# A change to a kernel

A Trainium2 kernel in raw Bass. Each change is traced through the code before it is run; then its result is given, and at the end why.

## The inputs

From the reference program:

~~~python
kernel_name = 'mk_conv_preact_d4_conv_nchw96_45f794'
~~~

The reference program's inputs, by name, type and shape:

~~~text
x: float32 [2, 96, 48, 48]
L0_conv_in_proj_w: float32 [384, 96]
L0_conv_conv_w: float32 [192, 1, 3, 3]
L0_conv_conv_b: float32 [192]
L0_conv_x_proj_w: float32 [4, 38, 192]
L0_conv_dt_proj_w: float32 [4, 192, 6]
L0_conv_dt_proj_b: float32 [4, 192]
L0_conv_A_log: float32 [4, 192, 16]
L0_conv_Ds: float32 [4, 192]
L0_conv_ln_g: float32 [192]
L0_conv_ln_b: float32 [192]
L0_conv_c1_w: float32 [384, 192, 1, 1]
L0_conv_c1_b: float32 [384]
L0_conv_bn1_g: float32 [384]
L0_conv_bn1_b: float32 [384]
L0_conv_bn1_m: float32 [384]
L0_conv_bn1_v: float32 [384]
L0_conv_c2_w: float32 [384, 1, 3, 3]
L0_conv_c2_b: float32 [384]
L0_conv_bn2_g: float32 [384]
L0_conv_bn2_b: float32 [384]
L0_conv_bn2_m: float32 [384]
L0_conv_bn2_v: float32 [384]
L0_conv_c3_w: float32 [96, 384, 1, 1]
L0_conv_c3_b: float32 [96]
L0_conv_se1_w: float32 [48, 96]
L0_conv_se1_b: float32 [48]
L0_conv_se2_w: float32 [96, 48]
L0_conv_se2_b: float32 [96]
L1_conv_weight: float32 [96, 96, 96]
L1_conv_bias: float32 [96]
L1_conv_mask: float32 [96, 96, 96]
L2_conv_diff_metric: float32 [96, 2, 2]
L3_conv_conv0_w: float32 [32, 32, 3, 3]
L3_conv_conv0_b: float32 [32]
L3_conv_conv05_w: float32 [64, 64, 1, 1]
L3_conv_conv05_b: float32 [64]
L3_conv_conv1_w: float32 [64, 64, 1, 1]
L3_conv_conv1_b: float32 [64]
L3_conv_conv2_w: float32 [96, 96, 3, 3]
L3_conv_conv2_b: float32 [96]
L3_conv_alpha_w1: float32 [8, 32]
L3_conv_alpha_b1: float32 [8]
L3_conv_alpha_w2: float32 [1, 8]
L3_conv_alpha_b2: float32 [1]
L3_conv_gfreq_w1: float32 [8, 32]
L3_conv_gfreq_b1: float32 [8]
L3_conv_gfreq_w2: float32 [128, 8]
L3_conv_gfreq_b2: float32 [128]
L3_conv_gsp_w1: float32 [8, 32]
L3_conv_gsp_b1: float32 [8]
L3_conv_gsp_w2: float32 [64, 8]
L3_conv_gsp_b2: float32 [64]
L3_conv_gfft_w1: float32 [8, 32]
L3_conv_gfft_b1: float32 [8]
L3_conv_gfft_w2: float32 [128, 8]
L3_conv_gfft_b2: float32 [128]
~~~

## The kernel

This version passes the check below. Parts that the changes do not touch are left out, as marked.

~~~python
from contextlib import ExitStack
import math
import numpy as np
import concourse.bass as bass
from concourse import mybir
F32 = mybir.dt.float32
BF16 = mybir.dt.bfloat16
I32 = mybir.dt.int32
ALU = mybir.AluOpType
ACT = mybir.ActivationFunctionType
AX = mybir.AxisListType
B, C, H, W = 2, 96, 48, 48
L = H * W
E = 2 * C
T = B * E // 128
R, N = 6, 16
K = 4
CH = 8 * W
NC = L // CH
BANK = 512
SEG = 2 * CH
NSEG = L // SEG
# ... lines 23 to 42 left out
    def sb(name, shape, dt=F32):
        return ctx.enter_context(nc.sbuf_tensor(f"{tag}_{name}", shape, dt))
# ... lines 45 to 72 left out
def group_norm(nc, tag, X, ps, gavg, st, outs, edges=(), gain=None, eps=1e-5):
    with ExitStack() as ctx:
        sb, sem = space(nc, ctx, tag)
# ... lines 76 to 134 left out
def l0_project(nc, ps, XG, XI, Z, ident, w, ahead):
    with ExitStack() as ctx:
        sb, sem = space(nc, ctx, "l0p")
# ... lines 138 to 144 left out
        s_pad, s_mm, s_eva, s_evd, s_diag, s_sum, s_tap, s_z, s_ze, s_silu, s_ahead = map(
            sem, "pad mm eva evd diag sum tap z ze silu ahead".split())
# ... lines 147 to 159 left out
        def _(pe):
            def chunk(half, q, b0, done):
                t, c = divmod(q, NC)
                for lo, hi, w0, b in parts[t]:
                    mm = pe.matmul(ps[lo:hi, bank(b0)], w_in[:, half * E + w0:half * E + w0 + hi - lo],
# ... lines 165 to 172 left out
            for j in range(2 * T):
                t, half = divmod(j, 2)
                if not half:
# ... lines 176 to 178 left out
                for i in range(MM):
                    dy, dx = divmod(i, 3)
                    for c in range(HB):
                        y0 = 8 * (HB * half + c) + dy
# ... lines 183 to 190 left out
        def _(act):
# ... lines 192 to 195 left out
            for j in range(2 * T):
                t, half = divmod(j, 2)
# ... lines 198 to 202 left out
                cs = slice(half * HB * CH, (half + 1) * HB * CH)
# ... lines 204 to 206 left out
        def _(dve):
# ... lines 208 to 213 left out
            for j in range(2 * T):
                t, half = divmod(j, 2)
                r0 = half * HB * 8
# ... lines 217 to 233 left out
def l0_steps(nc, a, ps, XI, Z, d, w_bc, w_dt, w_up, al):
    with ExitStack() as ctx:
        sb, sem = space(nc, ctx, "l0s")
        NE, NW, ND = 3, 2, 4
        UN = L // SEG
        U = K * T * UN
        one, neg_col = sb("one", [128, 1]), sb("neg_col", [128, 1])
        na = sb("na", [128, K * T, 2 * N])
# ... lines 242 to 265 left out
        def place(i):
            g = i // UN
            return g, g // K, g % K, i % UN * SEG
# ... lines 269 to 271 left out
        def _(sp):
# ... lines 273 to 289 left out
            for i in range(U + 1):
                if i < U:
                    g, t, k, c0 = place(i)
                    sp.wait_ge(s_dl, i + 1)
                    sp.dma_start(d["dlt"][g, :, c0:c0 + SEG], dl[:, i % ND, :]).then_inc(s_dst[i % ND], 16)
                if i:
                    g, t, k, c0 = place(i - 1)
# ... lines 297 to 304 left out
            for i in range(ND):
                sp.wait_ge(s_dst[i], 16 * (U // ND))
                sp.wait_ge(s_vst[i], 16 * (U // ND))
# ... lines 308 to 311 left out
        def _(pe):
# ... lines 313 to 326 left out
            def x_unit(i):
                g, _, _, c0 = place(i)
# ... lines 329 to 341 left out
            for i in range(2, U):
# ... lines 343 to 347 left out
        def _(act):
# ... lines 349 to 379 left out
            for i in range(U + 1):
                if i < U:
# ... lines 382 to 393 left out
                if i < U:
# ... lines 395 to 411 left out
                        evacuate(q)
                for m in range(2):
                    if i == 3 + 5 * m:
                        cast_hi(m)
                    if i == 6 + 5 * m:
                        cast_mid(m)
        @block.vector
        def _(dve):
            dve.memset(neg_col[:, :], -1.0).then_inc(s_one, 1)
            dve.wait_ge(s_in, 16)
            for c in range(NC):
                dve.wait_ge(s_dt, c + 1)
                for k in range(2, K):
                    rows = slice(32 * k, 32 * k + 32)
                    ins = dve.tensor_scalar(scan_order(P, k)[rows, 8 * c:8 * c + 8, :],
                                            ps[rows, c * BANK:c * BANK + CH].rearrange("p (h w) -> p h w", w=W),
                                            one[rows, :], None, ALU.add)
                ins.then_inc(s_pd, 1)
            for i in range(U + 1):
                if i < U:
                    dve.wait_ge(s_e, i + 1)
                    if i >= ND:
                        dve.wait_ge(s_vv, i - ND + 1)
                        dve.wait_ge(s_dst[i % ND], 16 * (i // ND))
                    dve.scalar_tensor_tensor(dl[:, i % ND, :], ps[:, base(i):base(i) + SEG], 0.0, e[:, i % NE, :],
                                             ALU.max, ALU.add).then_inc(s_s, 1)
                if i:
                    ln = log(i - 1)
                    dve.wait_ge(s_ln, i)
                    dve.scalar_tensor_tensor(ln, u[:, (i - 1) % NW, :], 1.0, ln, ALU.add, ALU.add).then_inc(s_q, 1)
                    dve.wait_ge(s_q, i)
                    dve.wait_ge(s_s, i)
                    ds = dl[:, (i - 1) % ND, :]
                    dve.scalar_tensor_tensor(ds, ln, 0.0, ds, ALU.min, ALU.add).then_inc(s_dl, 1)
        @block.gpsimd
        def _(pool):
            def remainder(m):
                pool.wait_ge(s_hi, m + 1)
                if m:
                    pool.wait_ge(s_lo, m)
                pool.tensor_tensor(rest[:, :], bc[:, m, :], parts[:, 0, :], ALU.subtract).then_inc(s_rest, 1)
            def last_part(m):
                pool.wait_ge(s_mid, m + 1)
                pool.wait_ge(s_rest, m + 1)
                if m:
                    pool.wait_ge(s_part[2], 16 * 4)
                pool.tensor_tensor(parts[:, 2, :], rest[:, :], parts[:, 1, :], ALU.subtract).then_inc(s_lo, 1)
            def turned(t):
                if t:
                    pool.wait_ge(s_vv, t * K * UN)
                pool.tensor_copy(XT[:, :].rearrange("p (w h) -> p h w", h=H), by_image(XI[:, t, :])).then_inc(s_xt, 1)
            def negative_u(i):
                pool.wait_ge(s_e, i + 1)
                if i >= NW:
                    pool.wait_ge(s_q, i - NW + 1)
                pool.tensor_scalar(u[:, i % NW, :], e[:, i % NE, :], -1.0, -1.0, ALU.mult, ALU.add).then_inc(s_up, 1)
            turned(0)
            for i in range(U):
                if i == 0:
                    negative_u(1)
                elif by_pool(i + 1) and i + 1 < U:
                    negative_u(i + 1)
                g, t, k, c0 = place(i)
                if i in (2 * K * UN - 10, 3 * K * UN - 10):
                    turned(t)
                src = XT[:, :] if k >= 2 else XI[:, t, :]
                src = src[:, ::-1] if k % 2 else src
                if k >= 2:
                    pool.wait_ge(s_xt, t + 1)
                pool.wait_ge(s_dl, i + 1)
                if i >= ND:
                    pool.wait_ge(s_vst[i % ND], 16 * (i // ND))
                pool.tensor_tensor(vv[:, i % ND, :], src[:, c0:c0 + SEG], dl[:, i % ND, :], ALU.mult).then_inc(s_vv, 1)
                for m in range(2):
                    if i == 4 + 5 * m:
                        remainder(m)
                    if i == 7 + 5 * m:
                        last_part(m)
def l0_scan(nc, a, ps, ident, Y, d):
    with ExitStack() as ctx:
# ... lines 492 to 499 stand in the diff
        sel = sb("sel", [3 * B * N, 2, N * 128], BF16)
        na = sb("na", [128, 2, 2 * N])
        r = sb("r", [128, NR, SEG])
        h = sb("h", [128, N, SEG])
# ... lines 504 to 511 stand in the diff
        s_cb = [sem(f"cb{i}") for i in range(NCB // 2)]
        s_scan, s_ub, s_hv, s_hp, s_y, s_evac = map(sem, ("scan", "ub", "hv", "hp", "y", "evac"))
        s_ds, s_dsum = sem("ds"), sem("dsum")
        s_turn, s_vt, s_vb = sem("turn"), sem("vt"), sem("vb")
        s_own, s_shared, s_tanh, s_w, s_b, s_c, s_S, s_init = map(
            sem, ("own", "shared", "tanh", "w", "b", "c", "S", "init"))
        PB, PC, PY = 0, SEG, 3 * BANK
        PDA = (5 * BANK, 8 * BANK - SEG)
        MID = SEG - BANK
        block = ctx.enter_context(nc.Block())
# ... lines 522 to 528 stand in the diff
        def by_pool(j):
            return j not in with_c
        def dve_steps(j):
            return taken[j]
# ... lines 533 to 544 stand in the diff
        def pieces(at):
            cut = (at // BANK + 1) * BANK
            return ((at, cut), (cut, at + SEG))
        def so_far(u):
            t, k, c0 = place(u)
            return scan_order(Y[:, t, :], k)[:, c0 // W:(c0 + SEG) // W, :]
        def y_pieces(u):
            k, full = place(u)[1], BANK // W
            if k < 2:
                flat = Y[:, place(u)[0], ::-1] if k else Y[:, place(u)[0], :]
                c0 = place(u)[2]
                return [(PY, PY + BANK, flat[:, c0:c0 + BANK]), (PY + BANK, PY + SEG, flat[:, c0 + BANK:c0 + SEG])]
            rows, cut = so_far(u), BANK % W
            return [(PY, PY + full * W, rows[:, 0:full, :]),
                    (PY + full * W, PY + BANK, rows[:, full, 0:cut]),
                    (PY + BANK, PY + BANK + W - cut, rows[:, full, cut:W]),
                    (PY + BANK + W - cut, PY + SEG, rows[:, full + 1:SEG // W, :])]
        def own_part(e):
            return slice(0, BANK) if e % 2 == 0 else slice(MID, SEG)
        def shared_part(e):
            return slice(BANK, SEG) if e % 2 == 0 else slice(0, MID)
        b_all, c_all, y_all = (ps[:, o:o + SEG] for o in (PB, PC, PY))
        da = [ps[:, o:o + SEG] for o in PDA]
        @block.sync
        def _(sp):
            def loads(u):
                t, k, c0 = place(u)
                i = u % 2
                if u >= 2:
                    sp.wait_ge(s_scan, (u - 1) * N + 1)
                if u % (K * NSEG) == 0:
                    sp.dma_start(sel[:, t % 2, :], a["sel"][t]).then_inc(s_sel[t % 2], 16)
                sp.dma_start(dlt[:, i, :], d["dlt"][t * K + k, :, c0:c0 + SEG]).then_inc(s_in[i], 16)
                sp.dma_start(na[:, i, :], d["na"][t * K + k]).then_inc(s_in[i], 16)
                sp.dma_start(Bp[:, i, :], d["bc"][k, 0, :, c0:c0 + SEG]).then_inc(s_in[i], 16)
                sp.dma_start(v[:, i, :], d["v"][t * K + k, :, c0:c0 + SEG]).then_inc(s_in[i], 16)
                sp.dma_start(Cp[:, i, :], d["bc"][k, 1, :, c0:c0 + SEG]).then_inc(s_in[i], 16)
            loads(0)
            sp.dma_start(Ds[:, :, :], a["Ds"]).then_inc(s_ds, 16)
            for j in range(J):
                u, n = divmod(j, N)
                if by_pool(j) and pool_steps(j) % 2 == 0:
                    t, k, c0 = place(u)
                    p = pool_steps(j)
                    if p >= NCB:
                        sp.wait_ge(s_hp, p - NCB + 2)
                    for i in range(2):
                        sp.dma_start(cb[64 * i:64 * i + 64, p % NCB:p % NCB + 2, :],
                                     d["cf"][k, 2 * t + i, n:n + 2, c0:c0 + SEG].unsqueeze(0)
                                     .to_broadcast([64, 2, SEG])).then_inc(s_cb[p % NCB // 2], 16)
                if n == (0 if u == 0 else 2) and u + 1 < U:
                    loads(u + 1)
            for i in range(2):
                sp.wait_ge(s_in[i], 16 * NLOAD * U // 2)
                sp.wait_ge(s_sel[i], 16 * ((T + 1 - i) // 2))
            for i in range(NCB // 2):
                sp.wait_ge(s_cb[i], 32 * len(range(2 * i, pool_steps(J), NCB)))
        @block.tensor
        def _(pe):
            def spread(rows, at, j, done):
                i, n = (j // N) % 2, j % N
                t = j // (N * NSEG * K)
                for lo, hi in pieces(at):
                    mm = pe.matmul(ps[:, lo:hi], sel[:, t % 2, n * 128:(n + 1) * 128], rows[:, i, lo - at:hi - at],
                                   start=True, stop=True)
                mm.then_inc(done, 1)
            def b_rows(j):
                u = j // N
                if j % N == 0:
                    pe.wait_ge(s_in[u % 2], (u // 2 + 1) * (16 * NLOAD))
                    t = u // (K * NSEG)
                    pe.wait_ge(s_sel[t % 2], 16 * (t // 2 + 1))
                if j:
                    pe.wait_ge(s_ub, j)
                if j - AHEAD - 1 > 0:
                    pe.wait_ge(s_hv, dve_steps(j - AHEAD - 1))
# ... lines 621 to 628 stand in the diff
                mm.then_inc(s_b, 1)
            def turn(u, half):
                i, t = u % 2, u // (K * NSEG)
                at = 2 * BANK
                if half == 0:
# ... lines 634 to 643 stand in the diff
                    o = half * PART + 128 * q
                    mm = pe.matmul(ps[:, at + 128 * q:at + 128 * q + 128], v[:, i, o:o + 128], ident[:, :],
                                   start=True, stop=True)
                mm.then_inc(s_turn, 1)
            def c_rows(j):
                if j:
                    pe.wait_ge(s_hv, dve_steps(j))
                u, n = divmod(j, N)
                turned = 2 * (u if n < TURN[1] else min(u + 1, U - 1))
                if turned:
                    pe.wait_ge(s_vt, turned)
                pe.wait_ge(s_ub, min(j + AHEAD + 1, J))
                spread(Cp, PC, j, s_c)
            def add_y(j):
                u, n = divmod(j, N)
                if n == 0 and u:
                    pe.wait_ge(s_evac, u)
                if by_pool(j):
                    pe.wait_ge(s_hp, pool_steps(j) // 2 * 2 + 2)
                    hc = hcp[:, pool_steps(j) % NHP, :]
                else:
                    pe.wait_ge(s_hv, dve_steps(j) + 1)
                    hc = hcv[:, dve_steps(j) % NHV, :]
                for lo, hi in pieces(PY):
                    mm = pe.matmul(ps[:, lo:hi], ident[:, :], hc[:, lo - PY:hi - PY],
                                   start=(n == 0), stop=(n == N - 1))
                mm.then_inc(s_y, 1)
                if place(u)[1] and 4 <= n < 4 + len(y_pieces(u)):
                    lo, hi, src = y_pieces(u)[n - 4]
                    pe.matmul(ps[:, lo:hi], ident[:, :], src, start=False, stop=False)
            for j in range(AHEAD + 1):
                b_rows(j)
            for j in range(J + LATE):
                if j < J and j % N in TURN and j // N + 1 < U:
                    turn(j // N + 1, TURN.index(j % N))
                if j < J and not by_pool(j):
                    c_rows(j)
                if j + AHEAD + 1 < J:
                    b_rows(j + AHEAD + 1)
                if j >= LATE:
                    add_y(j - LATE)
        @block.vector
        def _(dve):
            dve.memset(floor[:, :], 0.5 * LOG_FLOOR).then_inc(s_init, 1)
            dve.wait_ge(s_ds, 16)
            dve.tensor_reduce(dsum[:, :], Ds[:, :, :], AX.X, ALU.add).then_inc(s_dsum, 1)
            def cumsum(u):
                i = u % 2
                dve.wait_ge(s_in[i], (u // 2 + 1) * (16 * NLOAD))
                if u % NSEG:
                    dve.wait_ge(s_S, u)
                    init = S[:, 1 - i, SEG - 1:SEG]
                else:
                    init = 0.0
                dve.tensor_tensor_scan(S[:, i, :], dlt[:, i, :], b_all, init, ALU.add, ALU.bypass
                                       ).then_inc(s_S, 1)
            def b_r(j):
                dve.wait_ge(s_tanh, j + 1)
                dve.wait_ge(s_b, j + 1)
                if j > AHEAD:
                    dve.wait_ge(s_c, dve_steps(j - AHEAD))
                rj = r[:, j % NR, :]
                dve.scalar_tensor_tensor(rj, rj, 1.0, b_all, ALU.add, ALU.mult).then_inc(s_ub, 1)
            def times_c(j):
                dve.wait_ge(s_scan, j + 1)
                dve.wait_ge(s_c, dve_steps(j) + 1)
                if dve_steps(j) >= NHV:
                    dve.wait_ge(s_y, with_c[dve_steps(j) - NHV] + 1)
                dve.tensor_tensor(hcv[:, dve_steps(j) % NHV, :], c_all, h[:, j % N, :], ALU.mult).then_inc(s_hv, 1)
            dve.wait_ge(s_b, 1)
            cumsum(0)
            for j in range(AHEAD):
                b_r(j)
            for j in range(J):
                u, n = divmod(j, N)
                if n == 10 and u + 1 < U:
                    dve.wait_ge(s_b, j + AHEAD + 1)
                    cumsum(u + 1)
                if j + AHEAD < J:
                    b_r(j + AHEAD)
                if j and not by_pool(j - 1):
                    times_c(j - 1)
                dve.wait_ge(s_own, j + 1)
                dve.wait_ge(s_shared, j + 1)
                if special(j):
                    dve.wait_ge(s_ub, j + 1)
                else:
                    dve.wait_ge(s_w, v_steps(j) + 1)
                init = h[:, n, SEG - 1:SEG] if u % NSEG else 0.0
                dve.tensor_tensor_scan(h[:, n, :], da[j % 2], r[:, j % NR, :], init, ALU.mult, ALU.add
                                       ).then_inc(s_scan, 1)
            if not by_pool(J - 1):
                times_c(J - 1)
        @block.gpsimd
        def _(pool):
            def times_v(j):
                if j % N == 0:
                    pool.wait_ge(s_in[(j // N) % 2], (j // N // 2 + 1) * (16 * NLOAD))
                pool.wait_ge(s_ub, j + 2)
                two = r[:, j % NR:j % NR + 2, :]
                pool.tensor_tensor(two, two, v[:, (j // N) % 2, :].unsqueeze(1).to_broadcast([128, 2, SEG]), ALU.mult
                                   ).then_inc(s_w, 2)
            def times_c(e):
                p = pool_steps(e)
                pool.wait_ge(s_scan, e + 2)
                pool.wait_ge(s_cb[p % NCB // 2], 32 * (p // NCB + 1))
                if p >= NHP:
                    pool.wait_ge(s_y, others[p - NHP + 1] + 1)
                pool.tensor_tensor(hcp[:, p % NHP:p % NHP + 2, :], cb[:, p % NCB:p % NCB + 2, :],
                                   h[:, e % N:e % N + 2, :], ALU.mult).then_inc(s_hp, 2)
            for j in range(0, J + AHEAD + 2, 2):
                if j < J and not special(j):
                    times_v(j)
                for e in (j - 5, j - 4):
                    if 0 <= e and e + 1 < J and by_pool(e) and pool_steps(e) % 2 == 0:
                        times_c(e)
        @block.scalar
        def _(act):
            act.wait_ge(s_init, 1)
            def store(u):
                t, k, _ = place(u)
                act.wait_ge(s_y, (u + 1) * N)
                if u:
                    act.wait_ge(s_evac, u)
                src = y_all.rearrange("p (r c) -> p r c", c=W)
                if k < K - 1:
                    act.activation(so_far(u), src, ACT.Copy).then_inc(s_evac, 1)
                else:
                    act.wait_ge(s_dsum, 1)
                    act.activation(so_far(u), src, ACT.Identity, scale=0.5, bias=dsum[:, t:t + 1]).then_inc(s_evac, 1)
            def decay(e, part, done):
                i, n = (e // N) % 2, e % N
                act.activation(da[e % 2][:, part], dlt[:, i, part], ACT.Exp, scale=na[:, i, n:n + 1]
                               ).then_inc(done, 1)
            def tanh(j):
                u, n, i = j // N, j % N, (j // N) % 2
                if n == 0:
                    act.wait_ge(s_in[i], (u // 2 + 1) * (16 * NLOAD))
                    act.wait_ge(s_S, u + 1)
                if j >= NR:
                    act.wait_ge(s_scan, j - NR + 1)
                act.activation(r[:, j % NR, :], S[:, i, :], ACT.Tanh, bias=floor[:, :],
# ... lines 786 to 808 stand in the diff
            decay(0, own_part(0), s_own)
            for j in range(J + LAG):
                u, n = j // N, j % N
                e = j - LAG
                if e >= 0:
                    if e:
                        act.wait_ge(s_scan, e)
                    decay(e, shared_part(e), s_shared)
                    if e + 1 < J:
                        if (e + 1) % N == 0:
                            act.wait_ge(s_in[(e + 1) // N % 2], ((e + 1) // N // 2 + 1) * (16 * NLOAD))
                        decay(e + 1, own_part(e + 1), s_own)
                if 0 < u < U:
                    scale(u, n)
                if n in EMPTY and u + 1 < U:
                    empty(u + 1, EMPTY.index(n))
                if n == FIRST and 0 < u < U:
                    store(u - 1)
                late = 0 < u < U and FIRST <= n < LAST
                if j < J and not late:
                    if 0 < u and n == LAST:
                        tanh(j - 1)
                    tanh(j)
                elif late and n > FIRST:
                    tanh(j - 1)
            store(U - 1)
            act.wait_ge(s_evac, U)
def l0_norm(nc, a, ps, Y, Z, d, ahead):
    with ExitStack() as ctx:
        sb, sem = space(nc, ctx, "l0n")
        yk = sb("yk", [128, 3, L])
        gb = sb("gb", [128, T, 2])
        avg = sb("avg", [128, 7, 128])
        rep = sb("rep", [128, 2, 128])
        iv = sb("iv", [128, T, L])
        sq = sb("sq", [128, 2, T, CH])
        var, root = sb("var", [128, CH]), sb("root", [128, 2, CH])
        s_in, s_dve, s_mean, s_yc, s_sq, s_var, s_eps, s_inv, s_root, s_rep, s_n, s_aff = map(
            sem, "in dve mean yc sq var eps inv root rep n aff".split())
        s_avg, s_z, s_ahead = sem("avg"), sem("z"), sem("ahead")
        NPC = 5
        wa, wb, ma, mb = (sb(n, [128, 2, NPC, C]) for n in ("wa", "wb", "ma", "mb"))
        s_pin, s_pout = ([sem(f"{n}{i}") for i in range(2)] for n in ("pin", "pout"))
        s_pair = sem("pair")
        CUT = [(o, min(o + NPC, PT)) for o in range(0, PT, NPC)]
        mix = [[(0, 0), (1, 1)], [(0, 2), (1, 3), (2, 4)], [(1, 5), (2, 6)]]
        ORDER = (1, 0, 2)
        block = ctx.enter_context(nc.Block())
        def bank(i):
            return slice(i * BANK, i * BANK + CH)
        def rep_bank(c, t):
            return bank(4 + 2 * (c % 2) + t // 2)
        def chunk(c):
            return slice(c * CH, (c + 1) * CH)
        @block.sync
        def _(sp):
            sp.dma_start(avg[:, :, :], a["avg"]).then_inc(s_avg, 16)
            for dst, src in ((gb[:, :, :], a["gb"]), (rep[:, :, :], a["rep"])):
                sp.dma_start(dst, src).then_inc(s_in, 16)
            sp.dma_start(Z[:, :, :], d["z"]).then_inc(s_z, 16)
            def pair_loads(n):
                lo, hi = CUT[n]
                if n >= 2:
                    sp.wait_ge(s_pout[n % 2], 16 * (n // 2))
                for dst, src in ((wa, "wa"), (ma, "ma"), (wb, "wb"), (mb, "mb")):
                    sp.dma_start(dst[:, n % 2, 0:hi - lo, :], a[src][:, lo:hi, :]).then_inc(s_pin[n % 2], 16)
            pair_loads(0)
            pair_loads(1)
            for dst, src in ahead:
                sp.dma_start(dst, src).then_inc(s_ahead, 16)
            for n, (lo, hi) in enumerate(CUT):
                sp.wait_ge(s_pair, 3 * (n + 1))
                sp.dma_start(d["pairs"][:, lo:hi, :], wa[:, n % 2, 0:hi - lo, :]).then_inc(s_pout[n % 2], 16)
                if n + 2 < len(CUT):
                    pair_loads(n + 2)
            sp.wait_ge(s_ahead, 16 * len(ahead))
            for i in range(2):
                sp.wait_ge(s_pout[i], 16 * len(CUT[i::2]))
        @block.tensor
        def _(pe):
# ... lines 889 to 984 left out
def l0_ffn(nc, ps, X, U, t3a, ident, w):
# ... lines 986 to 991 left out
    with ExitStack() as ctx:
        sb, sem = space(nc, ctx, "l0f")
# ... lines 994 to 1006 left out
        s_diag, s_sum = map(sem, "diag sum".split())
# ... lines 1008 to 1013 left out
        def _(pe):
# ... lines 1015 to 1020 left out
            def c1_chunk(j, c):
# ... lines 1022 to 1024 left out
                for f, (lo, hi, t) in enumerate(feeds[b]):
                    mm = pe.matmul(ps[:, bank(6 + r % 2)], c1[lo:hi, t, ot * 128:(ot + 1) * 128],
                                   U[lo:hi, t, c * CH:(c + 1) * CH], start=(f == 0), stop=(f == 1))
# ... lines 1028 to 1036 left out
            def taps(n):
                j, half = divmod(n, 2)
                ot = tiles[j][1]
                pe.wait_ge(s_diag, MM * (ot + 1))
                pe.wait_ge(s_ev, NC * j + (NC if half else HB + 1))
                if n >= 2:
                    pe.wait_ge(s_tap, OWN * (n - 2) + 1)
                for i in range(MM):
                    dy, dx = divmod(i, 3)
                    for c in range(HB):
                        y0 = HR * half + 8 * c + dy
# ... lines 1048 to 1052 left out
            for n in range(2 * NJ):
                j, half = divmod(n, 2)
                taps(n)
                for c in range(HB * half, HB * half + HB):
# ... lines 1057 to 1067 left out
        def _(act):
# ... lines 1069 to 1081 left out
            def finish(n):
                j, half = divmod(n, 2)
                b, ot = tiles[j]
                act.wait_ge(s_tap, OWN * (n + 1))
                act.activation(t3[b][:, ot, HB * CH * half:HB * CH * (half + 1)], acc[:, n % 2, :], ACT.Relu,
# ... lines 1087 to 1094 left out
            for n in range(2 * NJ):
                j, half = divmod(n, 2)
                if n:
                    finish(n - 1)
                for c in range(HB * half, HB * half + HB):
# ... lines 1100 to 1112 left out
        def _(dve):
# ... lines 1114 to 1129 left out
            for n in range(2 * NJ):
                j, half = divmod(n, 2)
                ot = tiles[j][1]
                r0 = HR * half
# ... lines 1134 to 1175 left out
def pair_channels():
# ... lines 1177 to 1182 left out
        for k, o, k2, lo, hi in parts:
# ... lines 1184 to 1191 left out
    assert keep.sum() == C * (C + 1) // 2
    return ci, cj, keep
def l1_pairs(nc, a, ps, X, pad, pairs, kern):
# ... lines 1195 to 1201 left out
    with ExitStack() as ctx:
        sb, sem = space(nc, ctx, "l1")
# ... lines 1204 to 1211 left out
        s_w, s_bias, s_sum, s_p, s_prod, s_used, s_fin, s_out = map(sem, "w bias sum p prod used fin out".split())
# ... lines 1213 to 1385 left out
def l2_diffuse(nc, ps, X, pad, ident, kern, ahead):
# ... lines 1387 to 1396 left out
        lo = g * C
# ... lines 1398 to 1401 left out
    npieces = [sum(p[0] == t for p in pieces) for t in range(DT)]
    with ExitStack() as ctx:
        sb, sem = space(nc, ctx, "l2")
# ... lines 1405 to 1409 left out
        s_dve, s_diag, s_tap, s_ptap, s_pe, s_sum, s_all = map(sem, "dve diag tap ptap pe sum all".split())
# ... lines 1411 to 1415 left out
        def half(tile, tl):
# ... lines 1417 to 1439 left out
        def _(act):
# ... lines 1441 to 1445 left out
            for tl in range(DT):
                act.wait_ge(s_rows[tl], 16 * npieces[tl])
                for i, tap in enumerate(pool_taps):
# ... lines 1449 to 1452 left out
                    dst = half(prod, g % NPR) if i else half(accp, tl)
# ... lines 1454 to 1459 left out
        def _(dve):
# ... lines 1461 to 1486 left out
            for b in range(B):
                dve.wait_ge(s_back[b], 16 * sum(p[4] == b for p in pieces))
# ... lines 1489 to 1512 left out
        sb, sem = space(nc, ctx, "l3g")
# ... lines 1514 to 1615 left out
def l3_forward(nc, a, ps, wg, ws, cs, d, tr, XG, G0):
    with ExitStack() as ctx:
        sb, sem = space(nc, ctx, "l3f")
# ... lines 1619 to 1647 left out
        def evac_count(q):
            return sum(by_dve(i) == by_dve(q) for i in range(q + 1))
# ... lines 1650 to 1794 left out
def l3_inverse(nc, a, ps, X, G0, w0g, d, out):
    with ExitStack() as ctx:
        sb, sem = space(nc, ctx, "l3i")
# ... lines 1798 to 1809 left out
        s_b0, s_in, s_V, s_M, s_edge, s_mm, s_ea, s_ed, s_sum, s_root, s_c2, s_x = map(
            sem, "b0 in V M edge mm ea ed sum root c2 x".split())
# ... lines 1812 to 1829 left out
        def evac_count(q):
            return sum(by_dve(i) == by_dve(q) for i in range(q + 1))
# ... lines 1832 to 1991 left out
        sb, _ = space(nc, ctx, "l3")
# ... lines 1993 to 2006 left out
def program(nc, a, x, out, layers=(0, 1, 2, 3)):
    with ExitStack() as ctx:
        sb, _ = space(nc, ctx, "net")
        ps = ctx.enter_context(nc.psum_tensor("ps", [128, 8 * BANK], F32))
# ... lines 2011 to 2019 left out
        if 0 in layers:
            d = {"dlt": nc.dram_tensor("dlt", (K * T, 128, L), F32).ap(),
                 "v": nc.dram_tensor("v", (K * T, 128, L), F32).ap(),
                 "z": nc.dram_tensor("z", (128, T, L), F32).ap(),
                 "na": nc.dram_tensor("na", (K * T, 128, 2 * N), F32).ap(),
                 "cf": nc.dram_tensor("cf", (K, 2 * T, N, L), F32).ap(),
                 "pairs": pairs, "bc": nc.dram_tensor("bc", (K, 2, 3 * B * N, L), BF16).ap()}
# ... lines 2027 to 2071 left out
def layout(v):
# ... lines 2073 to 2084 left out
    w_dt = np.zeros((128, T, K, 32), f)
    w_up = np.zeros((K, 32, T, K, 128), f)
    one = np.zeros((K, 32, 1), f)
# ... lines 2088 to 2092 left out
    for t in range(T):
        for k in range(K):
            w_up[k, B * R, t, k] = db[:, t, k]
        for b in range(B):
            rows = image[t] == b
            for k in range(K):
# ... lines 2099 to 2104 left out
    a["w_up"] = w_up.reshape(128, T * K, 128)
    a["A"] = row_tiles(np.ascontiguousarray(np.transpose(v[p + "A_log"], (1, 0, 2)))).reshape(128, T * K, N)
    sel = np.zeros((T, 3, B, N, N, 128), f)
    for t in range(T):
        for b in range(B):
            for n in range(N):
                sel[t, :, b, n, n, image[t] == b] = 1
    a["sel"] = sel.reshape(T, 3 * B * N, N * 128).astype(mybir.dt.np(BF16))
# ... lines 2113 to 2147 left out
    S = s[idx] + np.diag(np.fft.fft(s).real)
# ... lines 2149 to 2167 left out
def layout3(v, a):
# ... lines 2169 to 2207 left out
    a["e11"] = np.outer(e.sum(1), e.sum(1)).reshape(1, H * H).astype(f)
    i, k = np.arange(H), np.arange(UH)
    full, half = 2 * np.pi * np.outer(i, i) / H, 2 * np.pi * np.outer(i, k) / W
    fh = np.concatenate([np.cos(full), -np.sin(full)], 1).astype(f)
    a["fh2"] = blocks(fh).reshape(2 * H, B, 2, H).transpose(0, 2, 1, 3).reshape(2 * H, 4 * H)
    a["fw"] = spread(np.concatenate([np.cos(half), -np.sin(half)], 1), np.concatenate([np.sin(half), np.cos(half)], 1))
# ... lines 2214 to 2216 left out
    c, s = wk * np.cos(half.T), wk * np.sin(half.T)
# ... lines 2218 to 2236 left out
~~~

## The check

Each version is built for the chip and then run in the instruction-level simulator with its race detector on. The run must end, and the outputs must be finite and agree with the reference within bounds. A version can fail by a data race, a semaphore race, a deadlock, NaN or inf, wrong values, a read of memory that it has not written, or a refusal by the build. The simulator fills memory that was never written with NaN and refuses most reads of bytes that still belong to an earlier tile. The race detector takes semaphore waits and drains, with what follows from them, as order. Queue order serves between TensorE's matmuls and transposes, except in the row-tile case below; on another engine it does not order a compute instruction's write after an earlier compute instruction's read, whatever the distance. It also counts as data races, when nothing orders them, two engines on one PSUM bank and 32-partition quadrant, reads included; two matmuls from different row tiles of one tiling mode into one bank and quadrant; and two Pool instructions in which different Q7 cores both read or both write the same 16 partitions, the cores being counted from each operand's start partition. A wait on an engine's compute instruction covers its earlier compute instructions. Most reads of SBUF or PSUM bytes last written under another tensor's name are refused, padding included.

## Change 1, to the kernel above

~~~diff
--- before.py
+++ after.py
@@ -492,8 +492,9 @@
         sb, sem = space(nc, ctx, "l0c")
         NR, NHV, NHP, NCB = 8, 3, 4, 4
         AHEAD, LATE, LAG = 4, 5, 6
-        BY_VECTOR = ((2, 5, 10, 13),)
-        SP, PART, TURN, EMPTY = 12, SEG // 2, (7, 9), (14, 15)
+        BY_VECTOR = ((4, 11), (2, 5, 10, 13))
+        SP, PART, TURN, EMPTY = (10, 11, 14, 15), SEG // 2, (7, 9), (14, 15)
+        COLS = 8 * len(SP) // 4 * 6
         dlt, v, S = (sb(n, [128, 2, SEG]) for n in ("dlt", "v", "S"))
         Ds, dsum = sb("Ds", [128, T, K]), sb("dsum", [128, T])
         Bp, Cp = (sb(n, [3 * B * N, 2, SEG], BF16) for n in ("Bp", "Cp"))
@@ -504,8 +505,8 @@
         hcv = sb("hcv", [128, NHV, SEG])
         hcp = sb("hcp", [128, NHP, SEG])
         cb = sb("cb", [128, NCB, SEG])
-        vt = sb("vt", [128, 2, PART + 24])
-        w = sb("w", [128, 2, SEG])
+        vt = sb("vt", [128, 2, PART + COLS])
+        w = sb("w", [128, len(SP), SEG])
         floor = sb("floor", [128, 1])
         s_in = [sem(f"in{i}") for i in range(2)]
         s_sel = [sem(f"sel{i}") for i in range(2)]
@@ -522,7 +523,7 @@
         U = T * K * NSEG
         J = U * N
         NLOAD = 5
-        with_c = [u * N + n for u in range(U) for n in BY_VECTOR[u % len(BY_VECTOR)]]
+        with_c = [u * N + n for u in range(U) for n in BY_VECTOR[1 if u // (K * NSEG) == 1 else u % 2]]
         others = [j for j in range(J) if j not in with_c]
         taken = [sum(i < j for i in with_c) for j in range(J + 1)]
         assert all(b == a + 1 and a // N == b // N for a, b in zip(others[::2], others[1::2]))
@@ -533,12 +534,16 @@
         def pool_steps(j):
             return j - taken[j]
         def special(j):
-            return j >= N and j % N in (SP, SP + 1)
+            return j >= N and j % N in ways(j // N)
+        def ways(u):
+            return SP[2:] if place(u)[0] == 1 else SP
         def v_steps(j):
             return sum(not special(i) for i in range(j))
+        def done_before(u):
+            return sum(len(ways(i)) for i in range(1, u))
         def scales(u):
             halves = ((0, 64), (64, 128)) if place(u)[0] == 1 else ((0, 128),)
-            return [(x, q, e, lo, hi) for x in range(2) for q in range(6) for e, (lo, hi) in enumerate(halves)]
+            return [(x, q, e, lo, hi) for x in range(len(ways(u))) for q in range(6) for e, (lo, hi) in enumerate(halves)]
         def place(u):
             t, k = divmod(u // NSEG, K)
             return t, k, u % NSEG * SEG
@@ -621,8 +626,8 @@
                 if not special(j):
                     spread(Bp, PB, j, s_b)
                     return
-                x = j % N - SP
-                pe.wait_ge(s_vb, 2 * (u - 1) + x + 1)
+                x = ways(u).index(j % N)
+                pe.wait_ge(s_vb, done_before(u) + x + 1)
                 for q in range(6):
                     mm = pe.matmul(ps[:, PB + 128 * q:PB + 128 * q + 128], w[:, x, 128 * q:128 * q + 128], ident[:, :],
                                    start=True, stop=True)
@@ -634,10 +639,12 @@
                     pe.wait_ge(s_in[i], (u // 2 + 1) * (16 * NLOAD))
                     pe.wait_ge(s_sel[t % 2], 16 * (t // 2 + 1))
                     pe.wait_ge(s_hv, dve_steps((u - 1) * N + TURN[0]))
-                    cols = sel[:, t % 2, 128 * SP:128 * SP + 256].rearrange("p (x c) -> p x c", c=128)[:, :, 0:128:127]
-                    for q in range(6):
-                        pe.matmul(ps[:, at + PART + 4 * q:at + PART + 4 * q + 4], Bp[:, i, 128 * q:128 * q + 128], cols,
-                                  start=True, stop=True)
+                    for x in range(0, len(ways(u)), 2):
+                        n = 128 * ways(u)[x]
+                        cols = sel[:, t % 2, n:n + 256].rearrange("p (x c) -> p x c", c=128)[:, :, 0:128:127]
+                        for q in range(6):
+                            o = at + PART + 4 * (6 * (x // 2) + q)
+                            pe.matmul(ps[:, o:o + 4], Bp[:, i, 128 * q:128 * q + 128], cols, start=True, stop=True)
                 else:
                     pe.wait_ge(s_vt, 2 * u - 1)
                 for q in range(3):
@@ -786,23 +793,24 @@
                                scale=na[:, i, N + n:N + n + 1]).then_inc(s_tanh, 1)
             def empty(u, half):
                 act.wait_ge(s_turn, 2 * (u - 1) + half + 1)
-                wide = PART if half else PART + 24
+                wide = PART if half else PART + 12 * len(ways(u))
                 act.activation(vt[:, half, 0:wide], ps[:, 2 * BANK:2 * BANK + wide], ACT.Copy).then_inc(s_vt, 1)
             def scale(u, n):
                 todo = scales(u)
-                for m in (2 * n, 2 * n + 1):
+                each = len(todo) // len(ways(u))
+                for m in range(2 * n, 2 * n + 2):
                     if m >= len(todo):
                         break
                     x, q, e, lo, hi = todo[m]
                     if m == 0:
                         act.wait_ge(s_vt, 2 * u)
-                        if u > 1:
-                            act.wait_ge(s_b, (u - 1) * N + SP + 2)
-                    o = PART + 4 * q + 2 * x + e
+                    if m % each == 0 and u > 1 and x < len(ways(u - 1)):
+                        act.wait_ge(s_b, (u - 1) * N + ways(u - 1)[x] + 1)
+                    o = PART + 4 * (6 * (x // 2) + q) + 2 * (x % 2) + e
                     ins = act.activation(w[:, x, 128 * q + lo:128 * q + hi],
                                          vt[:, q // 3, 128 * (q % 3) + lo:128 * (q % 3) + hi],
                                          ACT.Copy, scale=vt[:, 0, o:o + 1])
-                    if 2 * (m + 1) % len(todo) == 0:
+                    if (m + 1) % each == 0:
                         ins.then_inc(s_vb, 1)
             FIRST, LAST = LAG + LATE, N - 1
             act.wait_ge(s_in[0], 16 * NLOAD)
~~~

### Trace

1. Inventory of the diff, in order.
- Constants: BY_VECTOR becomes ((4, 11), (2, 5, 10, 13)), SP becomes (10, 11, 14, 15), and COLS = 8*4//4*6 = 48.
- Buffers: `vt` grows to [128, 2, 432] and `w` to [128, 4, 768].
- `with_c` depends on the unit, which moves `taken`, `others` and the `cb`/`hcp`/`hcv` slots.
- `special`, `ways`, `done_before` and `scales` depend on the row tile.
- `b_rows` changes its `s_vb` count and `w` slot.
- `turn` writes two groups of scale columns into bank 2.
- `empty` changes its width. `scale` changes its `s_b` waits, column offsets and `s_vb` increments.

2. Numbers. L = 2304, SEG = 768, NSEG = 3, T = 3, U = 36, J = 576, and a row tile has 12 units. Units 12..23 use (2, 5, 10, 13). Elsewhere even units use (4, 11). Does the pairing assertion hold? With (4, 11) the others are 0-1, 2-3, 5-6, 7-8, 9-10, 12-13, 14-15. With the four-element set they are 0-1, 3-4, 6-7, 8-9, 11-12, 14-15. Both counts are even, so pairs stay inside a unit.

3. Pool totals. `taken[J]` = 36 + 48 + 36 = 120, so Pool takes 456 steps. Each `cb` pair slot is used 114 times, and the last SP wait asks 32*114, the number raised. Pool looks at `e in (j - 5, j - 4)`, so odd starts such as 5, 7, 9 are reached (j = 10, 12, 14). Slots p%4 are 0 or 2, so no slice runs past 4.

4. Is `place` defined when `ways` needs it? `with_c` uses arithmetic only; `special` and `ways` are first called inside the engine blocks, after `def place`. The name resolves.

5. Pool skips special pairs (10, 11) and (14, 15), whose starts are even. `s_w` rises by 2 per remaining pair, and the scan waits `v_steps(j) + 1`. For j = 12 in unit 1, v_steps = 16 + 10 = 26; Pool has then raised 28 after pair (12, 13). The counts match.

6. Could a load overwrite `v` too early, now that Pool does not touch 14 and 15? `loads(u)` waits `s_scan, (u - 1) * N + 1`. Scan 13 of unit u-2 waited for `s_w` of pair (12, 13), Pool's last read. The PE reads of `v` in `turn` come before `s_turn`, `s_vt`, `s_vb`, `s_b`, `s_ub` and a special scan. That chain orders them too.

7. PSUM in `turn`. It starts at 1024. Transposes end at 1408 and x = 2, q = 5 ends at 1408 + 44 + 4 = 1456, inside bank 2. The operand starts are 1280 and 1792, and 1792 + 256 = 2048 is the row's end. All use `start=True` with no accumulation there. `empty` copies 384 + 48 = 432, or 408 in tile 1, exactly what was written. `scale` reads PART + 4*(6*(x//2)+q) + 2*(x%2) + e, the matching order of x and image.

8. Bank 2 is shared with `c_all`. `turn` half 0 at n = 7 waits `s_hv` for every vector step below 7, the last of which is step 4 or 5. No `c_rows` falls between 7 and 9 in either set; half 1 waits `s_vt, 2 * u - 1`. `c_rows` at 10 or 11 waits `s_vt` 2*(u+1), both empties. In the last unit min(u+1, 35) gives 70, all that is raised.

9. Bank 1 is shared by PB and PC. Does DVE's read for step 11 meet PE writing? `c_rows(11)` waits `s_ub` 16. DVE at loop 12 first does `b_r(16)`, which waits `s_b` 17 and `s_c` up to step 11, then `times_c(11)`. `b_rows(17)` waits `s_hv` for steps below 12. No PE write of bank 1 is open during the read. The same holds for step 4. `cumsum` at n = 10 waits for `b_rows(14)`; `c_rows(10)` or `(11)` waits for a later `s_ub`.

10. `scale` counts. Four ways give 4*6 = 24 entries with each = 6; tile 1 gives 2*6*2 = 24 with each = 12. Entries run two per n, ending at n = 11. `s_vb` rises at the end of each x, in all len(ways(u)) times. `done_before(13)` = 11*4 + 2 = 46 and `b_rows` asks 46 + x + 1. Correct.

11. Write after read on `w`. Unit u waits s_b >= (u-1)*16 + ways(u-1)[x] + 1 at the start of each x. At u = 24, x = 2 and 3 have no wait of their own, since unit 23 has two ways. Slots 2 and 3 were last read in unit 11, and the x = 1 wait for 23*16 + 16 lies later in the same PE stream. Closed by that wait.

12. Write after read on `vt`, same engine ACT. `empty(u+1, 0)` at n = 14 overwrites columns that x = 2, 3 read through n = 11. `turn` at PE loop 7 follows only `b_rows(11)`, so `s_turn` does not cover the last reads of x = 3. Does something else? At n = 14 ACT has waited `s_scan` for scan 7, and that scan waited `s_shared` 8, raised by ACT at n = 13. That instruction is later than the last `scale`, and a wait on it covers earlier ones. Ordered through `act.wait_ge(s_scan, e)`.

13. Deadlock? `b_rows(10)` at PE loop 5 needs ACT n = 2, which needs scan 11 of the previous unit. `b_rows(11)` at loop 6 needs n = 5. `b_rows(14)` at loop 9 needs n = 8, hence scan 1. `b_rows(15)` at loop 10 needs n = 11, hence scan 4 and `store(u-1)`, whose last `add_y` is at PE loop 4. In tile 1 ACT at n = 0 waits for `b_rows(14)` of the previous unit, PE loop 9 there, while the decays needed are issued. No cycle.

14. Pool slot reuse is now tighter. `times_c(9)` in a (4, 11) unit needs `add_y(6)` at PE loop 11. That loop's `c_rows(11)` needs `b_r(15)` at DVE loop 11, after scan 10, which does not need `times_c(9)`. It also needs both empties, at ACT n = 14 and 15, which of the scans need only those through 8. SP now waits for the previous pair (14, 15) before `loads(u+1)`; Pool reaches it at n = 2, well before PE loop 7. It progresses.

15. Space. `w` adds 6144 bytes and `vt` 192. The printed shapes of this stage sum to about 156.3 KB, plus 27.6 KB for `Y` if it is a float32 [128, 3, 2304] tile. The enclosing allocations are left out, so the total cannot be formed.

16. Weighing. Counts, slots, columns and orders agree for first, tile-edge and last units. The riskiest new access is the `vt` overwrite after the longer set of scale reads, closed by the `s_scan` wait through `s_shared`. Unseen outer buffers leave a small space risk. The forecast is a pass.

Verdict before the run: it passes the check (chance of passing: 84 in 100).

### Result

The version passed the check. It also gave the right result on a Trainium2 chip.

## Why change 1 passed

A near version failed with a data race:

~~~text
RaceCondition: Single-core race (core 0)
WRITE(l0c_w) without proper synchronization with prior op READ(l0c_w) which is PE instruction #2583, but this WRITE is only synchronized with PE instructions through #2582.
Prior Instruction I-6713 :  PE Matmult wait:S[l0c_vb]>=67 out=[dt.float32@ps_set:[[4096, 128], [1, 128]]] in=[dt.float32@net_ident_set:[[128, 128], [1, 128]], dt.float32@l0c_w_set:[[3072, 128], [1, 128]]] start_tensor_calc=True stop_tensor_calc=True tile_size=(128, 128) tile_position=(0, 0) 
[cut]
~~~

From that version to this one:

~~~diff
--- before.py
+++ after.py
@@ -805,6 +805,6 @@
                     if m == 0:
                         act.wait_ge(s_vt, 2 * u)
-                    if m % each == 0 and u > 1:
-                        act.wait_ge(s_b, (u - 1) * N + max(SP[x], ways(u)[x]) + 1)
+                    if m % each == 0 and u > 1 and x < len(ways(u - 1)):
+                        act.wait_ge(s_b, (u - 1) * N + ways(u - 1)[x] + 1)
                     o = PART + 4 * (6 * (x // 2) + q) + 2 * (x % 2) + e
                     ins = act.activation(w[:, x, 128 * q + lo:128 * q + hi],
~~~

The easiest place to break is reuse of a `w` slot where the number of ways changes. In unit 23, `ways(23)` is (14, 15), so slot 0 is read by `b_rows` at step 14. In unit 24, `ways(24)` is (10, 11, 14, 15) and ACT refills slot 0 for step 10. The wait must therefore follow the previous reader: `act.wait_ge(s_b, (u - 1) * N + ways(u - 1)[x] + 1)` gives 23*16 + 15 = 383.

The near version used `max(SP[x], ways(u)[x])`, which at u = 24, x = 0 is 10, so it waited only for 379. Its message names a PE read of `l0c_w` with `S[l0c_vb]>=67`. `done_before(23)` is 44 + 22 = 66, so 67 is exactly unit 23, x = 0. The writer is likely unit 24's first `scale`. Its `s_vt` wait of 48 covers PE through the last matmul of `turn(24, 1)`, which directly precedes that `b_rows`. This fits an order through #2582 and not #2583.

At x = 1, 2 and 3 both forms are safe. Slot 1 waits for 384 in this version. The near form asked only for 380 there, but by n = 3 ACT has waited `s_scan` 381, and before that scan DVE's `b_r(384)` waited `s_b` 385. Slots 2 and 3 were last read in unit 11, earlier in the PE stream.

The deciding rule comes from the check and the message: a write on another engine needs a semaphore wait that covers the earlier read.

The trace in hindsight. The forecast was right. Step 11 decided it: it keyed the wait to `ways(u-1)[x]` and covered slots 2 and 3 at u = 24 through the x = 1 wait. It did not work out slot 0, where the near version broke, though its formula gives 383 there.

Step 6 is false for u = 2: "Scan 13 of unit u-2 waited for `s_w` of pair (12, 13), Pool's last read". In unit 0 nothing is special, so Pool's last read of `v` is pair (14, 15), covered by scan 15's wait for `s_w` 16. The conclusion stands.

Step 13 says that `b_rows(15)` needs `store(u-1)`. Its reason is false: at n = 11 ACT calls `scale(u, n)` before `store(u - 1)`, so the last `s_vb` increment does not depend on the store; the need comes through `s_ub`, since `b_r(14)` waits for `tanh(14)`, which ACT issues at n = 15, after the store. Its tile 1 sentence also fails at u = 12, where `ways(11)[0]` is 10 and ACT waits for `b_rows(10)`, at PE loop 5. The dependence at u = 12 is weaker than the step assumed; that of `b_rows(15)` reaches ACT n = 15, which waits for scans through 8, and the store, whose last `add_y` is at PE loop 4, and neither needs `b_rows(15)`, so its finding of no cycle stands.

Steps 15 and 16 left space open because the outer allocations are left out. The build and the chip run settle that it fits.

To carry over. When the steps that use a rotating buffer differ between units, key each write-after-read wait to the step at which the previous unit read that slot, and compute it at both boundaries where the pattern changes.
